# A change to a kernel

A Trainium2 kernel in raw Bass for eight cores. Each change is traced through the code before it is run; then its result is given, and at the end why.

## The inputs

From the reference program:

~~~python
kernel_name = 'mk_hybrid_d1_jaxref_1024_4c5985'
~~~

The reference program's inputs, by name, type and shape, before any split over the cores:

~~~text
L0_attn_a_x: float32 [8, 2048, 1024]
L0_attn_a_w_in: float32 [3072, 1024]
L0_attn_a_b_in: float32 [3072]
L0_attn_a_w_out: float32 [1024, 1024]
L0_attn_a_b_out: float32 [1024]
L0_attn_b_ln_g: float32 [1024]
L0_attn_b_ln_b: float32 [1024]
L0_attn_b_Wq: float32 [1024, 1024]
L0_attn_b_Wkv: float32 [1024, 128]
L0_attn_b_null_kv: float32 [2, 64]
L0_attn_b_null_attn_bias: float32 [16]
L0_attn_b_pb_w0: float32 [1, 1024]
L0_attn_b_pb_b0: float32 [1024]
L0_attn_b_pb_ln0_g: float32 [1024]
L0_attn_b_pb_ln0_b: float32 [1024]
L0_attn_b_pb_w1: float32 [1024, 1024]
L0_attn_b_pb_b1: float32 [1024]
L0_attn_b_pb_ln1_g: float32 [1024]
L0_attn_b_pb_ln1_b: float32 [1024]
L0_attn_b_pb_w2: float32 [1024, 16]
L0_attn_b_pb_b2: float32 [16]
L0_attn_b_Wo: float32 [1024, 1024]
L0_attn_b_out_ln_g: float32 [1024]
L0_attn_b_out_ln_b: float32 [1024]
L0_ffn_gate_W: float32 [1024, 8]
L0_ffn_W1: float32 [8, 1024, 512]
L0_ffn_b1: float32 [8, 512]
L0_ffn_W2: float32 [8, 512, 1024]
L0_ffn_b2: float32 [8, 1024]
L0_ffn_Ws1: float32 [1024, 512]
L0_ffn_bs1: float32 [512]
L0_ffn_Ws2: float32 [512, 1024]
L0_ffn_bs2: float32 [1024]
L0_ffn_route_scale: float32 []
~~~

## The kernel

This version passes the check below. Parts that the changes do not touch are left out, as marked.

~~~python
import contextlib
import numpy as np
import concourse.bass as bass
import concourse.mybir as mybir
from concourse.bass_utils import run_bass_kernel_spmd
F32 = mybir.dt.float32
BF16 = mybir.dt.bfloat16
AF = mybir.ActivationFunctionType
Alu = mybir.AluOpType
AX = mybir.AxisListType.X
NCORES = 8
L = 2048
D = 1024
NLT = 16
# ... lines 15 to 20 left out
TILE = [8 * (k % 3) + k // 3 for k in range(NTILE)]
NYS = 4096 + 128 * NCOL
def ts(i, n=128):
    return slice(i * n, (i + 1) * n)
def build_nc():
# ... lines 26 to 28 left out
    X = din("x", [L, D])
# ... lines 30 to 72 left out
    OUT = nc.dram_tensor("out", [L, D], F32, kind="ExternalOutput").ap()
    def dscr(name, shape, dtype=BF16):
        return nc.dram_tensor(name, shape, dtype, kind="Internal")
    WinT_b = dscr("winT_b", [24, 128, 8, 128]).ap()
    WoutT_b = dscr("woutT_b", [8, 128, 1024]).ap()
    W1_b = dscr("w1_b", [8, 128, 4, 8, 128]).ap()
    W2_b = dscr("w2_b", [8, 128, 4, 1024]).ap()
    Ws1_b = dscr("ws1_b", [128, 4, 8, 128]).ap()
    Ws2_b = dscr("ws2_b", [128, 4, 1024]).ap()
    XN = dscr("xn", [L, D]).ap()
    YS = dscr("ys", [NYS, D], F32).ap()
    TBLh = dscr("tbl", [NHEAD, TW])
    TBL = TBLh.ap()
    NBh = dscr("nullb", [NHEAD, 1], F32)
    stack = contextlib.ExitStack()
    sm = {n: stack.enter_context(nc.semaphore(n)) for n in (
        "a_exp", "a_oproj", "a_pj", "a_pjm", "a_qk", "a_ratio", "a_recip",
        "a_red", "a_res", "a_sum",
        "b_av", "b_bias_ev", "b_bias_mm", "b_bvrow", "b_exp", "b_flip",
        "b_kev", "b_lnd", "b_mul", "b_norm", "b_nullz", "b_onorm", "b_oproj",
        "b_proj", "b_qev", "b_qk", "b_rb", "b_rec", "b_res",
        "b_rstd", "b_sumsq", "b_var", "b_vev", "b_vlog",
        "b_vmm", "b_vones", "b_vrev", "b_wscaled", "c_ones", "c_rs",
        "d_cast", "d_const", "d_eb0",
        "d_ffn_cast", "d_nb", "d_out", "d_outln",
        "d_pbw1", "d_tbl", "d_wkv", "d_wo", "d_wq",
        "d_b2", "d_xn", "d_ws", "f_oh", "f_map", "f_xidx", "f_b1", "f_first", "f_gb",
        "f_gelu", "f_gext", "f_gl", "f_gsum", "f_gtr", "f_m", "f_rank",
        "f_res", "f_rt", "f_sgelu", "f_sig", "f_sres", "f_sw1", "f_sw2",
        "f_t", "f_tot", "f_totb", "f_w1", "f_w2", "f_widx", "f_xt", "f_yev",
        "ln_aggr", "ln_copy", "ln_log", "ln_norm", "ln_rstd", "ln_stats",
# ... lines 104 to 110 stand in the diff
    for n in (
        "d_w1", "d_w2", "d_xs",
    ):
        sm[n] = [stack.enter_context(nc.semaphore(f"{n}{i}"))
                 for i in range(3)]
    for n in ("d_ys", "d_yg"):
        sm[n] = [stack.enter_context(nc.semaphore(f"{n}{i}"))
                 for i in range(4)]
    sm["d_x"] = [stack.enter_context(nc.semaphore(f"d_x{i}"))
                 for i in range(4)]
    sm["d_win"] = [stack.enter_context(nc.semaphore(f"d_win{i}"))
                   for i in range(6)]
    sm["d_eb"] = [stack.enter_context(nc.semaphore(f"d_eb{i}r"))
                  for i in range(4)]
    def sbuf(name, shape, dtype):
        return stack.enter_context(nc.sbuf_tensor(name, shape, dtype))
    stream = sbuf("stream", [128, NLT, 1024], F32)
    xnT = sbuf("xnT", [128, 8, 2048], BF16)
    arA = sbuf("arA", [128, 24576], BF16)
    arB = sbuf("arB", [128, 8192], BF16)
    arC = sbuf("arC", [128, 10240], BF16)
    arD = sbuf("arD", [128, 6144], BF16)
    xn_tok = sbuf("xn_tok", [128, 2, 1024], BF16)
    ident = sbuf("identb", [128, 128], BF16)
    ident32f = sbuf("ident32f", [128, 128], F32)
    ones1 = sbuf("ones1", [1, 128], BF16)
    ones1f = sbuf("ones1f", [1, 128], F32)
    onesc = sbuf("onesc", [128, 1], BF16)
    cm8 = sbuf("cm8", [128, 1], F32)
    epsb = sbuf("epsb", [128, 1], F32)
    eps2b = sbuf("eps2b", [128, 1], F32)
    lnscr = sbuf("lnscr", [128, 12], F32)
    bnst = sbuf("bnst", [128, 4, 6], F32)
# ... lines 144 to 156 left out
    pbc = sbuf("pbc", [128, 6, 8], F32)
    pbb2c = sbuf("pbb2c", [16, 1], F32)
    lnb = sbuf("lnb", [128, 4, 16], F32)
    lnmv = sbuf("lnmv", [128, 16, 2], F32)
    onrm = lnb.ap().rearrange("p a b -> p (a b)").rearrange(
        "p (a b) -> p a b", b=4)
    Sa = sbuf("Sa", [128, 2, 64], F32)
    Ra = sbuf("Ra", [128, 2, 64], F32)
    bqk = sbuf("bqk", [128, 9], F32)
    gwt = sbuf("gwt", [128, 2, 16], F32)
    gext = sbuf("gext", [128, 16, 9], BF16)
    widx = sbuf("widx", [128, NTILE], mybir.dt.uint32)
    b1all = sbuf("b1all", [128, NTILE, 4], F32)
    routef = sbuf("routef", [128, 230], F32)
    routeb = sbuf("routeb", [128, 536], BF16)
    psA_h = stack.enter_context(nc.psum_tensor("psA", [128, 2048], F32))
    psB_h = stack.enter_context(nc.psum_tensor("psB", [128, 2048], F32))
    psA = psA_h.ap()
    psB = psB_h.ap()
    psA_bf = psA_h.ap().bitcast(BF16)
    psB_bf = psB_h.ap().bitcast(BF16)
    def cb(ar, off, shape):
        v = ar.ap()[:, off:off + int(np.prod(shape))]
        if len(shape) > 1:
            names = " ".join(f"d{i}" for i in range(len(shape)))
            v = v.rearrange(f"p ({names}) -> p {names}",
                            **{f"d{i}": s for i, s in enumerate(shape)})
        return v
    def cf(ar, off, shape):
        v = ar.ap().bitcast(F32)[:, off // 2:off // 2 + int(np.prod(shape))]
        if len(shape) > 1:
            names = " ".join(f"d{i}" for i in range(len(shape)))
            v = v.rearrange(f"p ({names}) -> p {names}",
                            **{f"d{i}": s for i, s in enumerate(shape)})
# ... lines 191 to 196 stand in the diff
    wrow = cb(arC, 0, [1024])[0:65, :]
    prow = cb(arC, 1024, [2048])[0:65, :]
    p0sq = [cb(arC, 3072, [512]), cb(arC, 3584, [512])]
    mtile = cb(arC, 4096, [512])
    rtile = cb(arC, 4608, [512])
    pmean = cf(arC, 5120, [512])
    pmsq = cf(arC, 6144, [512])
    pvar = cf(arC, 7168, [512])
    xn0 = cb(arD, 0, [4, 1024])
    onesf = cf(arD, 4096, [128])
    posc = cf(arD, 4352, [16])
    rcol = cf(arD, 4384, [6, 16])
    pco = cf(arD, 4576, [5, 8])
    pcs = cf(arD, 4656, [8])
    pc5 = cf(arD, 4672, [8])
    rowt = cb(arD, 4688, [48])
    rowst = cb(arD, 4736, [128])[0:48, :]
    w0T = cf(arD, 4864, [8])
    vT = cb(arA, 0, [8, 2048])
    qkb = cb(arA, 16384, [2, 2, 2048])
    woa = cb(arB, 0, [8, 1024])
    wring = cb(arC, 0, [6, 8, 128])
    esum = [cf(arC, 6144, [1024]), xn_tok.ap().rearrange(
        "p a c -> p (a c)").bitcast(F32)]
    swp = [cb(arB, 0, [3072]), cb(arB, 3072, [3072]), cb(arC, 0, [3072])]
    def qswap(p):
        return swp[2 if p == 7 else p % 2][:, 0:2048]
    def kswap(p):
        return swp[2 if p == 7 else p % 2][:, 2048:3072]
    escr = cb(arD, 0, [1024])
    RhT = cb(arD, 1024, [2, 128])[0:32, :, :]
# ... lines 228 to 245 left out
    xnTf = xnT.ap().rearrange("p a c -> p (a c)")
# ... lines 247 to 255 left out
    before, tbefore = routeb[:, 0:128], routeb[:, 128:256]
# ... lines 257 to 275 left out
    optT = xnT
# ... lines 277 to 313 left out
    def abank(u):
        return (psA[:, 0:1024], psA[:, 1024:2048], psB[:, 0:1024])[u % 3]
# ... lines 316 to 333 left out
    def sbank(n):
        return psA[:, (n % 2) * 1024:(n % 2) * 1024 + 1024].rearrange(
# ... lines 336 to 339 left out
    def ybank(lt):
        return (psA, psB)[lt % 4 // 2][:, ts(lt % 2, 1024)]
# ... lines 342 to 362 left out
    def ln_stats(v, st, lt):
        pa, g = lt % 2, (st - 1) * 16 + lt
        v.bn_stats(bnst[:, 2 * pa, :], stream[:, lt, 0:512])
        v.bn_stats(bnst[:, 2 * pa + 1, :],
                   stream[:, lt, 512:1024]).then_inc(sm["ln_stats"], 1)
        v.wait_ge(sm["ln_stats"], g + 1)
        v.bn_aggr(lnscr[:, 4 * pa:4 * pa + 2],
                  bnst[:, 2 * pa:2 * pa + 2, :].rearrange("p a b -> p (a b)")
                  ).then_inc(sm["ln_aggr"], 1)
    def ln_rstd(a, st, lt):
        pa, g = lt % 2, (st - 1) * 16 + lt
        a.wait_ge(sm["ln_aggr"], g + 1)
        if g >= 2:
            a.wait_ge(sm["ln_norm"], g + 15)
        a.activation(lnscr[:, 4 * pa + 2:4 * pa + 3],
                     lnscr[:, 4 * pa + 1:4 * pa + 2], AF.Ln,
                     bias=eps2b[:] if st == 2 else epsb[:],
                     scale=1.00001 if st == 2 else 1.0
                     ).then_inc(sm["ln_log"], 1)
        a.wait_ge(sm["ln_log"], g + 1)
        a.activation(lnscr[:, 4 * pa + 3:4 * pa + 4],
                     lnscr[:, 4 * pa + 2:4 * pa + 3], AF.Exp,
                     scale=-0.5).then_inc(sm["ln_rstd"], 1)
    def xrow(st, lt):
        if st == 0:
            return xn0[:, lt % 4, :]
        return xtok[:, lt, :] if st in FFN_LN else xn_tok[:, lt % 2, :]
    def ln_norm(v, st, lt):
        pa, g = lt % 2, (st - 1) * 16 + lt
        v.wait_ge(sm["ln_rstd"], g + 1)
        v.tensor_scalar(xrow(st, lt), stream[:, lt, :],
                        lnscr[:, 4 * pa:4 * pa + 1],
                        lnscr[:, 4 * pa + 3:4 * pa + 4],
                        op0=Alu.subtract, op1=Alu.mult
                        ).then_inc(sm["ln_norm"], 1)
    def ln_transpose(t, st, lt):
        base = 2048 + (lt % 2) * 1024
        t.wait_ge(sm["ln_norm"], st * 16 + lt + 1)
        for j in range(8):
            i = t.transpose(psB_bf[:, base + j * 128:base + (j + 1) * 128],
                            xrow(st, lt)[:, ts(j)], ident[:])
        i.then_inc(sm["ln_trans"], 1)
    def ln_copy(v, st, lt):
        base = 2048 + (lt % 2) * 1024
        v.wait_ge(sm["ln_trans"], st * 16 + lt + 1)
        v.tensor_copy(xnT[:, :, lt * 128:(lt + 1) * 128],
                      psB_bf[:, base:base + 1024].rearrange(
                          "p (a c) -> p a c", a=8)
                      ).then_inc(sm["ln_copy"], 1)
    def ln_vector(v, st, lts):
        ln_stats(v, st, lts[0])
        for i, lt in enumerate(lts):
            ln_norm(v, st, lt)
            if i + 1 < len(lts):
                ln_stats(v, st, lts[i + 1])
            ln_copy(v, st, lt)
    def sync_prog(e):
        for dst, src in [(w0T, PbW0T), (posc, PosC),
                         (binT[:], BinT), (b1T[:], B1T), (bs1T[:], Bs1T),
                         (rsb[:], RS), (lngT[:], LnG), (tb16[:, 2:3], NabC),
                         (pbc[:, 0, :], PbB0), (pbc[:, 1, :], PbL0G),
                         (pbc[:, 2, :], PbL0B), (pbc[:, 3, :], PbB1),
                         (pbc[:, 4, :], PbL1G), (pbc[:, 5, :], PbL1B),
                         (pbb2c[:], PbB2), (ident32f[:], Ident),
                         (routef[:], RouteF)]:
            e.dma_start(dst, src).then_inc(sm["d_const"], 16)
        e.wait_ge(sm["p_zero"], 1)
        e.wait_ge(sm["p_dve"], 11)
        for r in range(3):
# ... lines 432 to 437 stand in the diff
                e.wait_ge(sm["p_tbl"], 4)
            if 2 <= p < 7:
                e.wait_ge(sm["a_qk"], 64 * (p - 1))
            for h in range(2):
                own = slice(64 * h, 64 * h + 64)
                other = slice(64 - 64 * h, 128 - 64 * h)
                e.dma_start(qswap(p)[other, :], qkb[own, p % 2, 0, :]
                            ).then_inc(sm["d_swap"], 16)
            e.wait_ge(sm["a_pj"], A_INDEX[("proj", p, 7)] + 1)
            for h in range(2):
                own = slice(64 * h, 64 * h + 64)
                other = slice(64 - 64 * h, 128 - 64 * h)
                e.dma_start(kswap(p)[other, :].rearrange(
                    "p (a c) -> p a c", a=2),
                    qkb[own, p % 2, 1, :].rearrange(
                        "p (a b c) -> p a b c", a=2, b=2)[:, :, 1, :]
                    ).then_inc(sm["d_swap"], 16)
        sync_ffn(e, 0)
        e.wait_ge(sm["d_tbl"], 16)
        for i in range(4):
            e.wait_ge(sm["d_ys"][i], ys_loads(1, i) * 16)
        for i in range(4):
            sync_results(e, 0, i)
        e.dma_start(arA.ap()[:, EBASE:EBASE + 8192].rearrange(
            "p (h x) -> p h x", h=16),
            bass.AP(TBLh, 0, [[1, 128], [TW, 16], [1, 512]])
            ).then_inc(sm["d_eb0"], 16)
        for i in range(4, 2 * NLT):
            sync_results(e, 0, i)
        for g in range(8, NGEN):
# ... lines 468 to 476 left out
        for i in range(2 * NLT):
            sync_results(e, 1, i)
        e.wait_ge(sm["d_out"], NLT * 16)
    def sync_ffn(e, f):
# ... lines 481 to 484 left out
        for lt in range(NLT):
            e.wait_ge(sm["ln_norm"], FFN_LN[f] * 16 + lt + 1)
# ... lines 487 to 494 left out
    def gpsimd_prog(e):
        e.memset(wrow, 0.0)
        e.memset(prow, 0.0).then_inc(sm["p_zero"], 1)
        e.wait_ge(sm["p_zero"], 1)
        for r, src in enumerate([PbW0, B0R, OnesR]):
            e.dma_start(wrow[32 * r:32 * r + 1, :], src
# ... lines 501 to 506 left out
        e.dma_start(pbw1r.rearrange("p a b c -> p (a b c)"),
                    PbW1t.rearrange("p a b c -> p (a b c)")
                    ).then_inc(sm["d_pbw1"], 16)
        e.wait_ge(sm["p_texp"], 1)
        e.wait_ge(sm["p_mask"], 1)
        e.dma_start(TBL, tblsb).then_inc(sm["d_tbl"], 16)
        e.wait_ge(sm["p_max"], 3)
# ... lines 514 to 521 left out
    def gpsimd_attn_a(e):
# ... lines 523 to 526 left out
        e.wait_ge(sm["p_tbl"], 4)
# ... lines 528 to 608 left out
                    weights2(k + 2)
        results(NTILE - 1)
        if f == 0:
            gpsimd_bweights(e)
    def gpsimd_bweights(e):
        e.wait_ge(sm["f_sw2"], 16)
        e.dma_start(wq, Wqm.rearrange("a p c -> p a c")
                    ).then_inc(sm["d_wq"], 16)
        e.wait_ge(sm["f_w2"], 2 * NTILE)
        e.dma_start(wkk, Wkkt).then_inc(sm["d_wkv"], 16)
        e.dma_start(wv, Wvt).then_inc(sm["d_wkv"], 16)
    def gpsimd_attn_b(e):
        e.wait_ge(sm["b_qev"], 32)
        e.wait_ge(sm["b_vrev"], 4)
        e.wait_ge(sm["b_kev"], 4)
        e.dma_start(wores, WoM.rearrange("a p c -> p a c")
                    ).then_inc(sm["d_wo"], 16)
        e.dma_start(outg_b, OutLnG.broadcast_to([128, D])
                    ).then_inc(sm["d_outln"], 16)
        e.dma_start(outb_b, OutLnB.broadcast_to([128, D])
                    ).then_inc(sm["d_outln"], 16)
    def tensor_prog(e):
        e.wait_ge(sm["c_ones"], 1)
        e.matmul(psB[:, 0:1], ones1f[:], rsb[:], start=True, stop=True
                 ).then_inc(sm["p_pe"], 1)
        e.wait_ge(sm["c_rs"], 1)
        e.wait_ge(sm["p_dve"], 3)
        e.matmul(psB[:, 0:5], onesf, pcs[:, 0:5], start=True, stop=True
                 ).then_inc(sm["p_pe"], 1)
        e.wait_ge(sm["d_cast"], 176)
        e.wait_ge(sm["p_dve"], 10)
# ... lines 640 to 657 stand in the diff
        tensor_attn_a(e)
# ... lines 659 to 684 stand in the diff
                tensor_pos_stat(e, rc, fc - 2)
            if rc > 0 and fc % 2 == 1:
                tensor_first_ln(e, 4 * rc - 4 + fc // 2)
    def tensor_first_ln(e, lt):
        if lt >= 2:
            e.wait_ge(sm["ln_copy"], lt - 1)
# ... lines 691 to 699 stand in the diff
            e.wait_ge(sm["p_dve"], 11)
            if rc > 0:
                e.wait_ge(sm["p_post"], 3 * rc)
        e.wait_ge(sm["p_l1_ev"], rc * 8 + fc + 1)
        e.matmul(psB[:, 0:512], ones128, h0fp[rc % 2][:, fc, :],
                 start=(fc == 0), stop=(fc == 7))
        e.wait_ge(sm["p_sq"], rc * 8 + fc + 1)
        e.matmul(psB[:, 512:1024], ones128, p0sq[fc % 2],
                 start=(fc == 0), stop=(fc == 7)).then_inc(sm["p_stat"], 1)
    def tensor_attn_a(e):
        def job(kind, p, i, part=(0, 8)):
            k = A_INDEX[(kind, p, i)]
            ps = pjbank(k)
            if k >= 2 and part[0] == 0:
                e.wait_ge(sm["a_pj"], k - 1)
            if kind == "proj":
                j, lsub = 3 * p + i // 4, i % 4
                if part[0] == 0:
                    e.wait_ge(sm["d_win"][j % 6], (j // 6 + 1) * 16)
                for kk in range(*part):
                    mm = e.matmul(ps, wring[:, j % 6, kk, :],
                                  xnT[:, kk, ts(lsub, 512)],
                                  start=(kk == 0), stop=(kk == 7))
            elif kind == "ratio":
                e.wait_ge(sm["a_ratio"], p + 1)
                mm = e.transpose(ps[0:32, 0:128], Ra[:, p % 2, 0:32],
                                 ident32f[:])
            elif kind == "spread":
                e.wait_ge(sm["a_pj"], A_INDEX[("ratio", p, 0)] + 1)
                for q in range(4):
                    mm = e.matmul(ps[:, ts(q)], hsel[:, 4 * i + q, :],
# ... lines 731 to 741 left out
        e.wait_ge(sm["ln_copy"], 16)
        e.wait_ge(sm["p_tbl"], 4)
# ... lines 744 to 746 left out
        for v in range(256):
# ... lines 748 to 754 left out
            for h in range(2):
                if 2 * v + h >= 3:
                    e.wait_ge(sm["a_exp"], 2 * v + h - 2)
                own = slice(64 * h, 64 * h + 64)
                other = slice(64 - 64 * h, 128 - 64 * h)
# ... lines 760 to 770 left out
                elif jobs and jobs[0][0] == "out":
# ... lines 772 to 777 left out
        for lt in range(NLT):
            if lt % 4 == 0:
                e.wait_ge(sm["a_pj"], A_INDEX[("spread", 7, lt // 4)] + 1)
            for dc in range(2):
                n = lt * 2 + dc
                ps = (psA, psB)[n % 6 // 4][:, ts(n % 6 % 4, 512)]
# ... lines 784 to 794 left out
    def tensor_ffn(e, f):
        st = FFN_LN[f]
        def gate(lt):
            e.wait_ge(sm["ln_copy"], st * 16 + lt + 1)
            for k in range(8):
                mm = e.matmul(psB[:, ts(lt, 8)], xnT[:, k, ts(lt)],
                              gatesb[:, k, :], start=(k == 0), stop=(k == 7))
            mm.then_inc(sm["f_gl"], 1)
        def shared1(lc):
            for m in range(4):
                if lc > 0:
                    e.wait_ge(sm["f_sgelu"], f * 16 + lc * 4 - 3 + m)
                for k in range(8):
                    mm = e.matmul(psA[:, ts(m, 512)], ws1[:, m, k, :],
                                  xnT[:, k, ts(lc, 512)],
# ... lines 810 to 836 left out
        def first(j):
            e.wait_ge(sm["d_w1"][j % 3], slot_loads(f, j) * 16)
            e.wait_ge(sm["f_xt"], 2 * (f * NTILE + j) + 2)
            for m in range(4):
# ... lines 841 to 843 left out
                for k in range(8):
                    o = m * 1024 + k * 128
                    mm = e.matmul(psA[:, ts(m, 256)],
# ... lines 847 to 864 left out
        for lt in range(NLT):
# ... lines 866 to 868 left out
        gate(NLT - 1)
# ... lines 870 to 888 left out
        for lt in range(NLT):
# ... lines 890 to 910 left out
    def tensor_bproj(e, c, i):
# ... lines 912 to 918 left out
        for k in range(8):
            w = wkk[:, k, :] if i == 0 else wq[:, k, ts(i - 1)]
            mm = e.matmul(psA[:, ts(n % 4, 512)], w, xnT[:, k, ts(c, 512)],
                          start=(k == 0), stop=(k == 7))
        mm.then_inc(sm["b_proj"], 1)
    def tensor_bvalues(e, c):
        if c >= 1:
            e.wait_ge(sm["b_vev"], c)
        for j in range(4):
            for k in range(8):
                mm = e.matmul(psB[:, ts(j, 64)], xnT[:, k, ts(4 * c + j)],
# ... lines 930 to 937 left out
    def tensor_attn_b(e):
# ... lines 939 to 953 left out
        for lt in range(4):
# ... lines 955 to 957 left out
        for c in range(4):
            e.wait_ge(sm["ln_copy"], 32 + 4 * c + 4)
# ... lines 960 to 993 left out
                e.wait_ge(sm["b_exp"], n + 1)
            else:
                e.wait_ge(sm["b_mul"], r + 1)
            for h in range(2):
                if t is None:
                    mm = e.matmul(obank(g)[:, h, :], vnul[:, h, :],
                                  pnull[:, g % 2, :], start=False, stop=False)
                else:
                    a = lead(g, t)
                    mm = e.matmul(obank(g)[:, h, a:512], vA[:, t, :],
                                  pring[:, r % 4, h, a:512],
                                  start=first, stop=last)
            mm.then_inc(sm["b_av"], 1)
        for n in range(SLOT0[NGEN] + 3):
            if n < SLOT0[NGEN]:
                g, t, r = SLOTS[n]
                scores(g, n, t)
            if n >= 3:
                g, t, r = SLOTS[n - 3]
                values(g, n - 3, t, r)
        e.wait_ge(sm["d_wo"], 16)
        e.wait_ge(sm["b_exp"], SLOT0[NGEN])
        for lt in range(NLT):
            e.wait_ge(sm["b_norm"], (24, 24, NGEN - 1, NGEN)[min(lt, 3)])
            if lt >= 4:
                e.wait_ge(sm["b_onorm"], lt - 3)
            for i in range(8):
                for dc in range(2):
                    mm = e.matmul(ybank(lt)[:, ts(dc, 512)],
                                  optT[:, i, ts(lt)],
                                  wores[:, i, ts(dc, 512)],
# ... lines 1025 to 1033 stand in the diff
        e.activation(rcol[:, 2, :], rcol[:, 3, :], AF.Ln, bias=epsb[:],
                     scale=1.0).then_inc(sm["p_act"], 1)
# ... lines 1036 to 1083 stand in the diff
                     scale=1.0).then_inc(sm["p_texp"], 1)
        scalar_attn_a(e)
        scalar_ffn(e, 0)
        scalar_attn_b(e)
        scalar_ffn(e, 1)
        for lt in range(NLT):
            e.wait_ge(sm["f_res"], 16 + lt + 1)
            e.dma_start(OUT[ts(lt), :], stream[:, lt, :]
                        ).then_inc(sm["d_out"], 16)
    def scalar_pos_table(e, rc):
# ... lines 1094 to 1108 stand in the diff
            p, qt, half = v // 32, v // 2 % 16, v % 2
            col = half * 32 + h * 16 + qt
            e.wait_ge(sm["a_qk"], u + 1)
            if u % 64 == 0 and p >= 2:
                e.wait_ge(sm["a_ratio"], p - 1)
            if h == 0:
                if v >= 1:
                    e.wait_ge(sm["a_exp"], 2 * v - 1)
                e.activation(escr, abank(u), AF.Exp, bias=-CSTAB, scale=0.125,
                             accum_out=Sa[:, p % 2, col:col + 1]
                             ).then_inc(sm["a_exp"], 1)
            else:
                if v >= 2:
                    e.wait_ge(sm["a_red"], v - 1)
                e.activation(esum[v % 2], abank(u), AF.Exp, bias=-CSTAB,
                             scale=0.125).then_inc(sm["a_exp"], 1)
    def scalar_ffn(e, f):
        for lt in range(NLT):
            ln_rstd(e, FFN_LN[f], lt)
        e.wait_ge(sm["f_gl"], (f + 1) * 16)
        e.activation(rt[0].rearrange("p a b -> p (a b)"), psB[:, 0:128],
                     AF.Sigmoid).then_inc(sm["f_sig"], 1)
        for lc in range(4):
            for m in range(4):
                e.wait_ge(sm["f_sw1"], f * 16 + lc * 4 + m + 1)
                if lc >= 2:
                    e.wait_ge(sm["f_sw2"], f * 16 + (lc - 2) * 4 + 4)
                e.activation(hsh[:, lc % 2, m, :], psA[:, ts(m, 512)],
                             AF.Gelu, bias=bs1T[:, m:m + 1], scale=1.0
                             ).then_inc(sm["f_sgelu"], 1)
        e.wait_ge(sm["f_b1"], f + 1)
        for j in range(NTILE):
            for m in range(4):
# ... lines 1142 to 1144 left out
                e.activation(hd[:, j % 2, m, :], psA[:, ts(m, 256)], AF.Gelu,
                             bias=b1all[:, TILE[j], m:m + 1], scale=1.0
                             ).then_inc(sm["f_gelu"], 1)
    def scalar_attn_b(e):
        for lt in range(4):
            ln_rstd(e, 2, lt)
        e.wait_ge(sm["b_bias_ev"], 1)
        for c in range(4):
            for i in range(1, 9):
# ... lines 1154 to 1157 left out
                e.activation(qT[:, i - 1, ts(c, 512)], psA[:, ts(n % 4, 512)],
                             AF.Identity, bias=bqk[:, i - 1:i], scale=1.0
# ... lines 1160 to 1162 left out
        def reciprocals(g):
            e.wait_ge(sm["b_av"], SLOT0[g + 1])
            ob = obank(g).rearrange("p h x -> p (h x)")
            e.activation(lnden, ob[64:128, :], AF.Ln
# ... lines 1167 to 1170 left out
            e.activation(recip, lnden, AF.Exp, scale=-1.0
                         ).then_inc(sm["b_rec"], 1)
        for g in range(NGEN):
            p = g % 8
            for n, t, r in slots(g):
                e.wait_ge(sm["b_qk"], n + 1)
                if t is None:
                    if g >= 2:
                        e.wait_ge(sm["b_av"], SLOT0[g - 2] + 2)
                    e.activation(pnull[0:2, g % 2, :], sbank(n)[0:2, 0, :],
                                 AF.Exp, bias=nb2[:, p:p + 1], scale=0.125
                                 ).then_inc(sm["b_exp"], 1)
                else:
# ... lines 1184 to 1186 left out
                    e.activation(ering[:, r % 3, :, a:512],
                                 sbank(n)[:, :, a:512], AF.Exp, bias=-CSTAB,
                                 scale=0.125).then_inc(sm["b_exp"], 1)
# ... lines 1190 to 1192 left out
        def rstd(lt):
            e.wait_ge(sm["b_var"], 2 * lt + 2)
            e.activation(onrm[:, lt, 3:4], onrm[:, lt, 2:3], AF.Ln,
                         bias=epsb[:], scale=1.0).then_inc(sm["b_vlog"], 1)
            e.wait_ge(sm["b_vlog"], lt + 1)
            e.activation(onrm[:, lt, 2:3], onrm[:, lt, 3:4], AF.Exp,
                         scale=-0.5).then_inc(sm["b_rstd"], 1)
        for lt in range(NLT):
# ... lines 1201 to 1203 left out
            e.activation(biased[:, 0:1024], ybank(lt), AF.Identity,
                         scale=1.0 / 1024.0, accum_out=onrm[:, lt, 0:1]
# ... lines 1206 to 1208 left out
            e.activation(biased[:, 1024:2048], ybank(lt), AF.Square,
# ... lines 1210 to 1213 left out
        rstd(NLT - 1)
    def vector_prog(e):
        for t, val in [(ones1, 1.0), (onesc, 1.0), (cm8, -CSTAB),
                       (epsb, 1e-5), (eps2b, 1e-10)]:
# ... lines 1218 to 1223 left out
        b0T = pbc[:, 0, :]
# ... lines 1225 to 1231 left out
                        ).then_inc(sm["p_dve"], 1)
        e.memset(onesf, 1.0).then_inc(sm["p_dve"], 1)
        e.wait_ge(sm["p_pe"], 2)
        e.tensor_scalar(pc5[:, 0:5], psB[:, 0:5], 1.0 / 1024.0, None,
                        op0=Alu.mult)
        e.tensor_scalar(pc5[:, 5:6], psB[:, 1:2], 2.0 / 1024.0, None,
                        op0=Alu.mult).then_inc(sm["p_dve"], 1)
        e.wait_ge(sm["p_dve"], 4)
        e.tensor_scalar(rcol[:, 0, :], posc, pc5[:, 3:4], pc5[:, 4:5],
                        op0=Alu.mult, op1=Alu.add)
        e.tensor_scalar(rcol[:, 1, :], posc, pc5[:, 0:1], pc5[:, 5:6],
                        op0=Alu.mult, op1=Alu.add).then_inc(sm["p_dve"], 1)
        e.wait_ge(sm["p_dve"], 5)
        e.tensor_tensor(rcol[:, 2, :], rcol[:, 1, :], posc, Alu.mult)
        e.tensor_tensor(rcol[:, 5, :], rcol[:, 0, :], rcol[:, 0, :], Alu.mult
                        ).then_inc(sm["p_dve"], 1)
        e.wait_ge(sm["p_dve"], 6)
        e.tensor_scalar(rcol[:, 1, :], rcol[:, 2, :], pc5[:, 2:3], None,
                        op0=Alu.add).then_inc(sm["p_dve"], 1)
        e.wait_ge(sm["p_dve"], 7)
        e.tensor_tensor(rcol[:, 3, :], rcol[:, 1, :], rcol[:, 5, :],
                        Alu.subtract).then_inc(sm["p_dve"], 1)
        e.wait_ge(sm["p_dve"], 8)
        e.tensor_scalar(rcol[:, 3, :], rcol[:, 3, :], 0.0, None, op0=Alu.max
                        ).then_inc(sm["p_dve"], 1)
        e.wait_ge(sm["p_act"], 2)
        e.tensor_tensor(rowt[:, 0:16], posc, rcol[:, 4, :], Alu.mult)
        e.tensor_copy(rowt[:, 16:32], rcol[:, 4, :])
        e.scalar_tensor_tensor(rowt[:, 32:48], rcol[:, 0, :], -1.0,
                               rcol[:, 4, :], op0=Alu.mult, op1=Alu.mult
                               ).then_inc(sm["p_dve"], 1)
# ... lines 1263 to 1282 stand in the diff
        e.wait_ge(sm["p_max"], 1)
        e.tensor_scalar(tb16[:, 1:2], tb16[:, 0:1], -1.0, None, op0=Alu.mult
                        ).then_inc(sm["p_max"], 1)
        e.wait_ge(sm["p_max"], 2)
        e.tensor_scalar(tb16[:, 3:4], tb16[:, 2:3], tb16[:, 1:2], -CSTAB,
                        op0=Alu.add, op1=Alu.add).then_inc(sm["p_max"], 1)
        e.memset(tblsb[:, 0:127], 0.0)
        e.memset(tblsb[:, 2175:2176], 0.0).then_inc(sm["p_mask"], 1)
        vector_attn_a(e)
        vector_ffn(e, 0)
        vector_attn_b(e)
        vector_ffn(e, 1)
        for lt in range(NLT):
# ... lines 1296 to 1301 stand in the diff
                e.wait_ge(sm["p_silu1"], (rc - 2) * 8 + fc + 1)
            e.tensor_scalar(h0[:, fc, :],
                            psA[:, 1024 + (fc % 2) * 512:
# ... lines 1305 to 1317 stand in the diff
        e.tensor_scalar(mtile, psB[:, 0:512], 1.0 / 1024.0, None,
                        op0=Alu.mult).then_inc(sm["p_post"], 1)
        e.wait_ge(sm["p_post"], 3 * rc + 1)
        e.tensor_tensor(pmsq, pmean, pmean, Alu.mult).then_inc(sm["p_post"], 1)
        e.wait_ge(sm["p_post"], 3 * rc + 2)
        if rc > 0:
            e.wait_ge(sm["p_mrstd"], rc)
# ... lines 1325 to 1341 stand in the diff
            ps = pjbank(k)
            e.wait_ge(sm["a_pjm"], k + 1)
            if kind == "proj":
                j, lsub = 3 * p + i // 4, i % 4
                if j % 3 < 2 and p >= 2:
                    e.wait_ge(sm["a_qk"], (p - 1) * 64)
                dst = (vT[:, p, ts(lsub, 512)] if j % 3 == 2
                       else qkb[:, p % 2, j % 3, ts(lsub, 512)])
                o = e.tensor_scalar(dst, ps, binT[:, j:j + 1], None,
                                    op0=Alu.add)
            elif kind == "ratio":
                o = e.tensor_copy(RhT[:, p % 2, :], ps[0:32, 0:128])
            elif kind == "spread":
                dst = vT[:, p, ts(i, 512)]
                o = e.tensor_tensor(dst, dst, ps, Alu.mult)
            else:
                dst = stream[:, i // 2, ts(i % 2, 512)]
                o = e.scalar_tensor_tensor(dst, ps, 1.0, dst, op0=Alu.mult,
                                           op1=Alu.add)
            o.then_inc(sm["a_pj"], 1)
        e.wait_ge(sm["d_tbl"], 16)
        for kind, p, i in A_HEAD:
            job(kind, p, i)
        for v in range(256):
            p, qt, half = v // 32, v // 2 % 16, v % 2
            for kind, jp, i in a_jobs(v):
                job(kind, jp, i)
            col = half * 32 + 16 + qt
            e.wait_ge(sm["a_exp"], 2 * v + 2)
            e.tensor_reduce(Sa[:, p % 2, col:col + 1], esum[v % 2],
                            axis=AX, op=Alu.add).then_inc(sm["a_red"], 1)
# ... lines 1373 to 1385 left out
        for n in range(32):
            ps = (psA, psB)[n % 6 // 4][:, ts(n % 6 % 4, 512)]
            dst = stream[:, n // 2, ts(n % 2, 512)]
# ... lines 1389 to 1392 left out
    def vector_route(e, f):
# ... lines 1394 to 1445 left out
        done(e.tensor_scalar(phi, phi, 12582912.0, 12582912.0,
                             op0=Alu.add, op1=Alu.subtract))
# ... lines 1448 to 1509 left out
    def vector_ffn(e, f):
        ln_vector(e, FFN_LN[f], list(range(NLT)))
# ... lines 1512 to 1515 left out
        for lt in range(NLT):
            e.wait_ge(sm["f_sw2"], f * 16 + lt + 1)
            for dc in range(2):
                o = stream[:, lt, ts(dc, 512)]
# ... lines 1520 to 1549 left out
    def vector_combine(e, f, lt):
        for c in range(2):
# ... lines 1552 to 1555 left out
            op = e.scalar_tensor_tensor(
                stream[:, lt, :], yg[i % 4], gwt[:, c, lt:lt + 1],
                stream[:, lt, :], op0=Alu.mult, op1=Alu.add)
# ... lines 1559 to 1579 left out
    def vector_attn_b(e):
# ... lines 1581 to 1594 left out
        for lt in range(NLT):
            ln_norm(e, 2, lt)
            if lt + 1 < NLT:
# ... lines 1598 to 1606 left out
            ln_copy(e, 2, lt)
# ... lines 1608 to 1623 left out
        for g in range(NGEN):
# ... lines 1625 to 1627 left out
            for n, t, r in slots(g):
# ... lines 1629 to 1639 left out
                if g >= 1 and t == 3:
                    if 8 <= g < 8 + NLT:
                        o = stream[:, g - 8, :]
# ... lines 1643 to 1648 left out
        def variance(lt):
# ... lines 1650 to 1654 left out
            e.scalar_tensor_tensor(o[:, 2:3], o[:, 1:2], 1.0 / 1024.0,
                                   o[:, 3:4], op0=Alu.mult, op1=Alu.subtract
                                   ).then_inc(sm["b_var"], 1)
        for lt in range(NLT):
# ... lines 1659 to 1663 left out
            e.scalar_tensor_tensor(yw, ybank(lt), onrm[:, lt, 0:1], outg_b,
                                   op0=Alu.subtract, op1=Alu.mult
                                   ).then_inc(sm["b_onorm"], 1)
            if lt + 1 < NLT:
# ... lines 1668 to 1671 left out
            e.scalar_tensor_tensor(stream[:, lt, :], yw, onrm[:, lt, 2:3],
                                   stream[:, lt, :], op0=Alu.mult,
# ... lines 1674 to 1798 left out
~~~

## The check

Each version is built for the chip and then run in the instruction-level simulator with its race detector on. The run must end, and the outputs must be finite and agree with the reference within bounds. A version can fail by a data race, a semaphore race, a deadlock, NaN or inf, wrong values, a read of memory that it has not written, or a refusal by the build. The simulator fills memory that was never written with NaN and refuses most reads of bytes that still belong to an earlier tile.

## Change 1, to the kernel above

~~~diff
--- before.py
+++ after.py
@@ -104,7 +104,7 @@
         "ln_trans", "p_center", "p_l0", "p_l1",
         "p_l1_ev", "p_l2", "p_lnst",
         "p_act", "p_dve", "p_pe", "d_aw",
-        "p_mask", "p_max", "p_mlog", "p_mrstd", "p_norm", "p_post",
+        "p_lnag", "p_lnm", "p_mask", "p_max", "p_mlog", "p_mrstd", "p_norm", "p_post",
         "p_silu0", "p_silu1", "p_sq", "p_stat", "p_tbl", "p_texp", "p_zero",
         "d_prow", "d_swap",
     )}
@@ -191,6 +191,8 @@
         return v
     xh1 = cb(arA, 0, [2, 8, 512])
     pbw1r = cb(arA, 8192, [8, 8, 128])
+    def xh(rc):
+        return xnT[:, :, 1536:2048] if rc == 2 else xh1[:, rc % 3, :, :]
     tblsb = cb(arA, 16384, [TW])[0:16, :]
     tbl32 = cf(arA, 20480, [2048])[0:16, :]
     h0fp = [cb(arB, 0, [8, 512]), cb(arB, 4096, [8, 512])]
@@ -432,6 +434,10 @@
             e.dma_start(prow[32 * r:32 * r + 1, :],
                         rowst[16 * r:16 * r + 16, :]
                         ).then_inc(sm["d_prow"], 16)
+        e.wait_ge(sm["d_pbw1"], 16)
+        for lt in range(NLT):
+            e.dma_start(stream[:, lt, :], X[ts(lt), :]
+                        ).then_inc(sm["d_x"][lt // 4], 16)
         for p in range(8):
             e.wait_ge(sm["a_pj"], A_INDEX[("proj", p, 3)] + 1)
             if p == 0:
@@ -640,18 +646,15 @@
         e.transpose(psB_bf[0:48, 1024:1152], rowt, ident[:]
                     ).then_inc(sm["p_pe"], 1)
         e.wait_ge(sm["d_prow"], 48)
-        tensor_pos_l0(e, 0, range(8))
+        for fc in range(8):
+            tensor_pos_l0(e, 0, fc)
         e.wait_ge(sm["d_pbw1"], 16)
         for rc in range(4):
             tensor_pos_l1(e, rc)
+            tensor_pos_stat(e, rc, 6)
+            tensor_pos_stat(e, rc, 7)
             if rc > 0:
                 tensor_pos_l2(e, rc - 1)
-            if rc < 3:
-                tensor_pos_l0(e, rc + 1, range(0, 2))
-            tensor_pos_stat(e, rc, 6)
-            tensor_pos_stat(e, rc, 7)
-            if rc < 3:
-                tensor_pos_l0(e, rc + 1, range(2, 8))
         for lt in range(12, 16):
             tensor_first_ln(e, lt)
         tensor_pos_l2(e, 3)
@@ -659,26 +662,28 @@
         tensor_ffn(e, 0)
         tensor_attn_b(e)
         tensor_ffn(e, 1)
-    def tensor_pos_l0(e, rc, fcs):
-        if rc > 1:
-            e.wait_ge(sm["p_tbl"], rc - 1)
-        for fc in fcs:
-            n = rc * 8 + fc
-            if n >= 2:
-                e.wait_ge(sm["p_silu0"], n - 1)
-            e.matmul(psA[:, ts(fc % 2, 512)], wrow[:, ts(fc)],
-                     prow[:, ts(rc, 512)], start=True, stop=True
-                     ).then_inc(sm["p_l0"], 1)
+    def tensor_pos_l0(e, rc, fc):
+        n = rc * 8 + fc
+        if rc == 3 and fc == 0:
+            e.wait_ge(sm["p_tbl"], 1)
+        if n >= 2:
+            e.wait_ge(sm["p_silu0"], n - 1)
+        e.matmul(psA[:, ts(fc % 2, 512)], wrow[:, ts(fc)],
+                 prow[:, ts(rc, 512)], start=True, stop=True
+                 ).then_inc(sm["p_l0"], 1)
     def tensor_pos_l1(e, rc):
-        e.wait_ge(sm["p_silu0"], rc * 8 + 8)
         for fc in range(8):
             n = rc * 8 + fc
+            if rc < 3:
+                tensor_pos_l0(e, rc + 1, fc)
+            if fc == 0:
+                e.wait_ge(sm["p_silu0"], rc * 8 + 8)
             if n >= 2:
                 e.wait_ge(sm["p_l1_ev"], n - 1)
             for k in range(8):
                 i = e.matmul(psA[:, 1024 + (fc % 2) * 512:
                                  1536 + (fc % 2) * 512],
-                             pbw1r[:, fc, k, :], xh1[:, rc % 2, k, :],
+                             pbw1r[:, fc, k, :], xh(rc)[:, k, :],
                              start=(k == 0), stop=(k == 7))
             i.then_inc(sm["p_l1"], 1)
             if fc >= 2:
@@ -691,9 +696,13 @@
         ln_transpose(e, 0, lt)
     def tensor_pos_l2(e, rc):
         e.wait_ge(sm["p_silu1"], rc * 8 + 8)
+        if rc < 2:
+            e.wait_ge(sm["p_silu0"], rc * 8 + 24)
+        else:
+            e.wait_ge(sm["p_tbl"], rc)
         for k in range(8):
             i = e.matmul(psA[0:16, 0:512], pbw2[:, k, :],
-                         xh1[:, rc % 2, k, :], start=(k == 0), stop=(k == 7))
+                         xh(rc)[:, k, :], start=(k == 0), stop=(k == 7))
         i.then_inc(sm["p_l2"], 1)
     def tensor_pos_stat(e, rc, fc):
         if fc == 0:
@@ -1025,9 +1034,6 @@
                                   start=(i == 0), stop=(i == 7))
             mm.then_inc(sm["b_oproj"], 1)
     def scalar_prog(e):
-        for lt in range(NLT):
-            e.dma_start(stream[:, lt, :], X[ts(lt), :]
-                        ).then_inc(sm["d_x"][lt // 4], 16)
         e.wait_ge(sm["d_const"], 17 * 16)
         e.wait_ge(sm["c_ones"], 1)
         e.wait_ge(sm["p_dve"], 9)
@@ -1036,48 +1042,30 @@
         e.wait_ge(sm["p_act"], 1)
         e.activation(rcol[:, 4, :], rcol[:, 2, :], AF.Exp, scale=-0.5
                      ).then_inc(sm["p_act"], 1)
-        scalar_pos_silu0(e, 0)
+        for fc in range(8):
+            scalar_pos_silu0(e, 0, fc)
         for rc in range(4):
-            h0 = h0fp[rc % 2]
+            if rc > 0:
+                scalar_pos_rstd(e, rc - 1)
             for fc in range(8):
+                if rc < 3:
+                    scalar_pos_silu0(e, rc + 1, fc)
+                if rc > 0:
+                    scalar_pos_silu1(e, rc - 1, fc)
                 e.wait_ge(sm["p_l1_ev"], rc * 8 + fc + 1)
                 if rc * 8 + fc >= 2:
                     e.wait_ge(sm["p_stat"], rc * 8 + fc - 1)
-                e.activation(p0sq[fc % 2], h0[:, fc, :], AF.Square
+                e.activation(p0sq[fc % 2], h0fp[rc % 2][:, fc, :], AF.Square
                              ).then_inc(sm["p_sq"], 1)
+                if rc > 0 and fc % 2 == 0:
+                    scalar_first_norm(e, 4 * rc - 4 + fc // 2)
             if rc > 0:
                 scalar_pos_table(e, rc - 1)
-            if rc == 0:
-                e.wait_ge(sm["p_lnst"], 17)
-                e.activation(lnb[:, 0, :], lnmv[:, :, 1], AF.Ln, bias=epsb[:],
-                             scale=1.0).then_inc(sm["p_act"], 1)
-                e.wait_ge(sm["p_act"], 3)
-                e.activation(lnb[:, 1, :], lnb[:, 0, :], AF.Exp, scale=-0.5
-                             ).then_inc(sm["p_act"], 1)
-            if rc < 3:
-                scalar_pos_silu0(e, rc + 1)
-            e.wait_ge(sm["p_lnst"], 18)
-            for lt in range(4 * rc, 4 * rc + 4):
-                if lt >= 4:
-                    e.wait_ge(sm["ln_trans"], lt - 3)
-                e.activation(xrow(0, lt), stream[:, lt, :], AF.Identity,
-                             bias=lnb[:, 2, lt:lt + 1],
-                             scale=lnb[:, 1, lt:lt + 1]
-                             ).then_inc(sm["ln_norm"], 1)
-            e.wait_ge(sm["p_post"], 3 * rc + 3)
-            if rc > 0:
-                e.wait_ge(sm["p_norm"], rc * 8)
-            e.activation(pvar, pvar, AF.Ln, bias=epsb[:], scale=1.0
-                         ).then_inc(sm["p_mlog"], 1)
-            e.wait_ge(sm["p_mlog"], rc + 1)
-            e.activation(rtile, pvar, AF.Exp, scale=-0.5
-                         ).then_inc(sm["p_mrstd"], 1)
-            for fc in range(8):
-                e.wait_ge(sm["p_norm"], rc * 8 + fc + 1)
-                e.activation(xh1[:, rc % 2, fc, :], h0[:, fc, :], AF.Silu,
-                             bias=pbc[:, 5, fc:fc + 1],
-                             scale=pbc[:, 4, fc:fc + 1]
-                             ).then_inc(sm["p_silu1"], 1)
+        scalar_pos_rstd(e, 3)
+        for fc in range(8):
+            scalar_pos_silu1(e, 3, fc)
+            if fc % 2 == 1:
+                scalar_first_norm(e, 12 + fc // 2)
         scalar_pos_table(e, 3)
         e.wait_ge(sm["p_max"], 2)
         e.activation(tblsb[:, 127:2175], tbl32, AF.Exp, bias=tb16[:, 1:2],
@@ -1094,15 +1082,41 @@
         e.wait_ge(sm["p_l2"], rc + 1)
         e.activation(tbl32[:, ts(rc, 512)], psA[0:16, 0:512], AF.Identity,
                      bias=pbb2c[0:16, :], scale=1.0).then_inc(sm["p_tbl"], 1)
-    def scalar_pos_silu0(e, rc):
-        if rc >= 2:
-            e.wait_ge(sm["p_l2"], rc - 1)
-        for fc in range(8):
-            e.wait_ge(sm["p_l0"], rc * 8 + fc + 1)
-            e.activation(xh1[:, rc % 2, fc, :], psA[:, ts(fc % 2, 512)],
-                         AF.Silu, bias=pbc[:, 2, fc:fc + 1],
-                         scale=pbc[:, 1, fc:fc + 1]
-                         ).then_inc(sm["p_silu0"], 1)
+    def scalar_pos_silu0(e, rc, fc):
+        if rc == 3 and fc == 0:
+            e.wait_ge(sm["p_l2"], 1)
+        e.wait_ge(sm["p_l0"], rc * 8 + fc + 1)
+        e.activation(xh(rc)[:, fc, :], psA[:, ts(fc % 2, 512)],
+                     AF.Silu, bias=pbc[:, 2, fc:fc + 1],
+                     scale=pbc[:, 1, fc:fc + 1]).then_inc(sm["p_silu0"], 1)
+    def scalar_pos_silu1(e, rc, fc):
+        e.wait_ge(sm["p_norm"], rc * 8 + fc + 1)
+        e.activation(xh(rc)[:, fc, :], h0fp[rc % 2][:, fc, :], AF.Silu,
+                     bias=pbc[:, 5, fc:fc + 1], scale=pbc[:, 4, fc:fc + 1]
+                     ).then_inc(sm["p_silu1"], 1)
+    def scalar_pos_rstd(e, rc):
+        g = slice(4 * rc, 4 * rc + 4)
+        e.wait_ge(sm["p_lnag"], rc + 1)
+        e.activation(lnb[:, 0, g], lnmv[:, g, 1], AF.Ln, bias=epsb[:],
+                     scale=1.0).then_inc(sm["p_act"], 1)
+        e.wait_ge(sm["p_post"], 3 * rc + 3)
+        if rc > 0:
+            e.wait_ge(sm["p_norm"], rc * 8)
+        e.activation(pvar, pvar, AF.Ln, bias=epsb[:], scale=1.0
+                     ).then_inc(sm["p_mlog"], 1)
+        e.wait_ge(sm["p_mlog"], rc + 1)
+        e.activation(rtile, pvar, AF.Exp, scale=-0.5
+                     ).then_inc(sm["p_mrstd"], 1)
+        e.wait_ge(sm["p_act"], 3 + 2 * rc)
+        e.activation(lnb[:, 1, g], lnb[:, 0, g], AF.Exp, scale=-0.5
+                     ).then_inc(sm["p_act"], 1)
+    def scalar_first_norm(e, lt):
+        e.wait_ge(sm["p_lnm"], lt // 4 + 1)
+        if lt >= 4:
+            e.wait_ge(sm["ln_trans"], lt - 3)
+        e.activation(xrow(0, lt), stream[:, lt, :], AF.Identity,
+                     bias=lnb[:, 2, lt:lt + 1], scale=lnb[:, 1, lt:lt + 1]
+                     ).then_inc(sm["ln_norm"], 1)
     def scalar_attn_a(e):
         for u in range(512):
             v, h = u // 2, u % 2
@@ -1263,20 +1277,13 @@
         e.wait_ge(sm["p_pe"], 3)
         e.tensor_copy(rowst, psB_bf[0:48, 1024:1152]
                       ).then_inc(sm["p_dve"], 1)
-        for lt in range(NLT):
-            pa = lt % 2
-            if lt % 4 == 0:
-                e.wait_ge(sm["d_x"][lt // 4], 64)
-            e.bn_stats(bnst[:, 2 * pa, :], stream[:, lt, 0:512])
-            e.bn_stats(bnst[:, 2 * pa + 1, :], stream[:, lt, 512:1024]
-                       ).then_inc(sm["p_lnst"], 1)
-            e.wait_ge(sm["p_lnst"], lt + 1)
-            i = e.bn_aggr(lnmv[:, lt, :],
-                          bnst[:, 2 * pa:2 * pa + 2, :]
-                          .rearrange("p a b -> p (a b)"))
-        i.then_inc(sm["p_lnst"], 1)
         for rc in range(4):
             vector_pos_mid(e, rc)
+        vector_pos_post(e, 3)
+        for fc in range(8):
+            vector_pos_norm(e, 3, fc)
+        for lt in range(12, 16):
+            ln_copy(e, 0, lt)
         e.wait_ge(sm["p_tbl"], 4)
         e.tensor_reduce(tb16[:, 0:1], tbl32, axis=AX, op=Alu.max
                         ).then_inc(sm["p_max"], 1)
@@ -1296,6 +1303,8 @@
             vector_combine(e, 1, lt)
     def vector_pos_mid(e, rc):
         h0 = h0fp[rc % 2]
+        if rc > 0:
+            vector_pos_post(e, rc - 1)
         for fc in range(8):
             e.wait_ge(sm["p_l1"], rc * 8 + fc + 1)
             if rc >= 2:
@@ -1305,13 +1314,25 @@
                                 1536 + (fc % 2) * 512],
                             pbc[:, 3, fc:fc + 1], None, op0=Alu.add
                             ).then_inc(sm["p_l1_ev"], 1)
-            if rc > 0 and fc % 2 == 1:
-                ln_copy(e, 0, 4 * rc - 4 + fc // 2)
-        if rc == 0:
-            e.wait_ge(sm["p_act"], 4)
-            e.scalar_tensor_tensor(lnb[:, 2, :], lnmv[:, :, 0], -1.0,
-                                   lnb[:, 1, :], op0=Alu.mult, op1=Alu.mult
-                                   ).then_inc(sm["p_lnst"], 1)
+            if rc > 0:
+                vector_pos_norm(e, rc - 1, fc)
+            if fc % 2 == 1:
+                vector_first_stats(e, 4 * rc + fc // 2)
+                if rc > 0:
+                    ln_copy(e, 0, 4 * rc - 4 + fc // 2)
+    def vector_first_stats(e, lt):
+        pa = lt % 2
+        if lt % 4 == 0:
+            e.wait_ge(sm["d_x"][lt // 4], 64)
+        e.bn_stats(bnst[:, 2 * pa, :], stream[:, lt, 0:512])
+        e.bn_stats(bnst[:, 2 * pa + 1, :], stream[:, lt, 512:1024]
+                   ).then_inc(sm["p_lnst"], 1)
+        e.wait_ge(sm["p_lnst"], lt + 1)
+        i = e.bn_aggr(lnmv[:, lt, :], bnst[:, 2 * pa:2 * pa + 2, :]
+                      .rearrange("p a b -> p (a b)"))
+        if lt % 4 == 3:
+            i.then_inc(sm["p_lnag"], 1)
+    def vector_pos_post(e, rc):
         e.wait_ge(sm["p_stat"], rc * 8 + 8)
         e.tensor_scalar(pmean, psB[:, 0:512], 1.0 / 1024.0, None,
                         op0=Alu.mult)
@@ -1325,17 +1346,19 @@
         e.scalar_tensor_tensor(pvar, psB[:, 512:1024], 1.0 / 1024.0, pmsq,
                                op0=Alu.mult, op1=Alu.subtract
                                ).then_inc(sm["p_post"], 1)
-        for fc in range(8):
-            e.tensor_tensor(h0[:, fc, :], h0[:, fc, :], mtile, Alu.subtract
-                            ).then_inc(sm["p_center"], 1)
-        if rc == 3:
-            for lt in range(12, 16):
-                ln_copy(e, 0, lt)
-        e.wait_ge(sm["p_mrstd"], rc + 1)
-        for fc in range(8):
-            e.wait_ge(sm["p_center"], rc * 8 + fc + 1)
-            e.tensor_tensor(h0[:, fc, :], h0[:, fc, :], rtile, Alu.mult
-                            ).then_inc(sm["p_norm"], 1)
+    def vector_pos_norm(e, rc, fc):
+        h0, g = h0fp[rc % 2], slice(4 * rc, 4 * rc + 4)
+        e.tensor_tensor(h0[:, fc, :], h0[:, fc, :], mtile, Alu.subtract
+                        ).then_inc(sm["p_center"], 1)
+        if fc == 0:
+            e.wait_ge(sm["p_mrstd"], rc + 1)
+            e.wait_ge(sm["p_act"], 4 + 2 * rc)
+            e.scalar_tensor_tensor(lnb[:, 2, g], lnmv[:, g, 0], -1.0,
+                                   lnb[:, 1, g], op0=Alu.mult, op1=Alu.mult
+                                   ).then_inc(sm["p_lnm"], 1)
+        e.wait_ge(sm["p_center"], rc * 8 + fc + 1)
+        e.tensor_tensor(h0[:, fc, :], h0[:, fc, :], rtile, Alu.mult
+                        ).then_inc(sm["p_norm"], 1)
     def vector_attn_a(e):
         def job(kind, p, i):
             k = A_INDEX[(kind, p, i)]
~~~

### Trace

1. The hunks, in diff order.
 - Semaphores `p_lnag` and `p_lnm` are added.
 - `xh(rc)` is added: slots 0, 1 and 0 of `xh1` for rc 0, 1, 3, and `xnT[:, :, 1536:2048]` for rc 2.
 - The 16 X loads move from `scalar_prog` to the sync queue, after the `prow` loads and `wait_ge(d_pbw1, 16)`.
 - On PE, l0 of the next chunk is interleaved per fc into l1, stat 6 and 7 go before l2, and l2 gets new waits.
 - On ACT, silu0(rc+1), silu1(rc-1), Square and first_norm interleave. The LN rstd is split into four groups.
 - On DVE, post and norm move one chunk later, and the LN statistics are spread over the fc loop.

2. X loads. `d_x[lt // 4]` gets 4 × 16 = 64, and `vector_first_stats` waits 64 at lt 0, 4, 8, 12. Could sync stall ahead of them? It waits `p_dve` 11, whose producers on DVE precede `vector_pos_mid` and read no X, and `d_pbw1`, which PE also needs before l1. The full count per semaphore is what the Trainium skill asks before DMA data is used. A few gpsimd lines before the `d_pbw1` DMA are left out. ACT reads `stream` only after `p_lnm`, which DVE raises after the d_x wait. Closed.

3. Who uses each xh slot? silu0(1) writes slot 1, unused before. silu0(3) writes slot 0, whose last readers are l1(0) and l2(0). `if rc == 3 and fc == 0: e.wait_ge(sm["p_l2"], 1)` covers l2(0), and l1(0) is earlier on PE. silu1(rc) overwrites xh(rc) in place after `p_norm`. That follows post(rc), which waits `p_stat` rc*8+8; stat follows l1_ev of fc 7, so every l1(rc) read is done. l2(rc) waits `p_silu1` rc*8+8.

4. Chunk 2 in xnT columns 1536 to 2047. ln_copy(lt) writes columns lt*128 on; lt 0 to 11 end at 1535. Does ln_copy(12) overwrite xh(2) before l2(2) has read it? PE order in the rc=3 trip is l1(3), stat 6, stat 7, l2(2), then first_ln(12). ln_copy(12) waits `ln_trans` 13. The Trainium skill says matmuls start and complete in program order on PE, so that count implies l2(2) is finished. l2(2) itself waits `p_silu1` 24, which orders the ACT writes too. The write to xnT precedes its l1 read by `p_silu0` 24.

5. psA bank 0 is shared by l0 at even fc and by l2. l2(0) comes after l0(2,7) and waits `p_silu0` 0*8+24 = 24, so all silu0(2) reads are done. l0(3,0) waits `p_tbl` 1, so table(0) has read l2(0). l2(1) waits `p_silu0` 32. l2(2) waits `p_tbl` 2 and l2(3) waits 3. Within l0, n=8 waits `p_silu0` 7, which is the reader of n=6 in the same bank. Banks 2 and 3 are guarded by `p_l1_ev` n-1; bank conflicts find no opening here.

6. psB. stat(rc,0) waits `p_post` 3*rc, after the post instructions have read banks 4 and 5. The transposes use bf16 base 2048 or 3072, banks 6 and 7, guarded by ln_copy lt-1.

7. Deadlock, first trip rc=0. PE l0(1,0) waits 7, met by silu0(0,*). l1(0,0) waits `p_silu0` 8. At fc=2, l0(1,2) waits 9, which ACT gives at fc=0; stat(0,0) waits Square 1, also at ACT fc=0. ACT fc=2 waits `p_l0` 11, issued at the start of PE fc=2, and `p_stat` 1 from that trip's end. DVE at odd fc needs only d_x. Progress holds.

8. Trip rc=1. DVE post(0) needs `p_stat` 8. ACT rstd(0) needs `p_lnag` 1 (lt 3, given in rc=0) and `p_post` 3. silu0(2,0) needs `p_l0` 17, silu1(0,0) needs `p_norm` 1. DVE gives it after `p_l1` 9, `p_mrstd` 1 and `p_act` 4. first_norm(0) follows Square at fc=0; PE's first_ln(0) at fc=1 waits `ln_norm` 1; DVE's ln_copy(0) at fc=1 follows it. ACT fc=6 waits `p_stat` 13, which is stat(1,4), issued at PE fc=6. No cycle.

9. Trip rc=2. PE l0(3,0) needs table(0), which ACT issues before rstd(1), after `p_l2` 1. l2(0) needed silu1(0,7) and silu0(2,7), both in ACT's rc=1 loop. rstd(1) needs `p_post` 6, `p_norm` 8 and `p_lnag` 2, all earlier. post(1) waits `p_mrstd` 1, already given.

10. The tail. ACT runs table(2), needing l2(2), then rstd(3) with `p_post` 12, `p_norm` 24, `p_lnag` 4. silu1(3,fc) needs norms 25 to 32; DVE issues all eight before ln_copy(12). first_norm(15) needs `ln_trans` 12, already met in rc=3. first_ln(14) waits `ln_copy` 13, DVE's next work. l2(3) waits `p_silu1` 32 and `p_tbl` 3. It ends.

11. `p_act`: it stands at 2 before the loop. rstd(rc) raises it to 3+2rc and 4+2rc, so the Ln result is waited for by `3 + 2 * rc` before Exp, and DVE waits `4 + 2 * rc` for `lnb[:, 1, g]`. lnmv reads: `p_lnag` sits on the last aggr of a group, behind the other three on the in-order queue, and aggr itself waits its `p_lnst`. DVE's own lnmv read follows `p_act`, which follows `p_lnag`. The old values 17 and 18 of `p_lnst` have no printed waiter left.

12. h0, mtile, rtile. center(rc,fc) follows post, whose `p_stat` wait covers Square and stat reads, and whose `p_post` wait covers mtile. The multiply waits `p_center` and, from fc 0, `p_mrstd`. rtile is rewritten only after `p_norm` rc*8. h0fp[rc%2] of chunk rc is written after `p_silu1` (rc-2)*8+fc+1, which the previous ACT trip gives. xn0 rows recycle after `ln_trans` lt-3. The DVE Skill hazard of a same-engine read-after-write is met by those waits.

13. Operands: ACT and DVE write bf16 to SBUF and read fp32 PSUM; the strided xnT slice has a unit inner step and is a plain matmul operand of 512 columns. No space is added. Later aliases such as `wring` or `vT` start behind `p_tbl` 4, which follows l2(3) and every silu1.

14. The riskiest new access is chunk 2's use of xnT under the later ln_copy(12..15); `ln_trans` on transposes behind l2(2) closes it. The interleaved order shows no cycle. Forecast: the version should pass, with residual risk in left-out lines.

Verdict before the run: it passes the check (chance of passing: 88 in 100).

### Result

The version passed the check.

## Why change 1 passed

A near version deadlocked:

~~~text
DeadlockException: Deadlock detected!
simulate(): machine quiescent with 5 timeline(s) still parked — deadlock:
  Core 0: ACT waits for PE, PE waits for ACT.
  Core 0: ACT is stuck at I-15936 (EventSemaphore, just before kernel.py:1089): p_l0 (Sem191) is 16 and must be >= 17. PE I-192 (Matmult, kernel.py:671) would add 1, but comes 2 instructions after I-190, where PE is stuck; 15 more instructions would add to it.
  Core 0: PE is stuck at I-190 (EventSemaphore, just before kernel.py:671): p_tbl (Sem212) is 0 and must be >= 1. ACT I-16001 (Activation, kernel.py:1083) would add 1, but comes 65 instructions after I-15936, where ACT is stuck; 3 more instructions would add to it.
[cut]
~~~

From that version to this one:

~~~diff
--- before.py
+++ after.py
@@ -193,5 +193,5 @@
     pbw1r = cb(arA, 8192, [8, 8, 128])
     def xh(rc):
-        return xnT[:, :, 1536:2048] if rc == 2 else xh1[:, rc % 2, :, :]
+        return xnT[:, :, 1536:2048] if rc == 2 else xh1[:, rc % 3, :, :]
     tblsb = cb(arA, 16384, [TW])[0:16, :]
     tbl32 = cf(arA, 20480, [2048])[0:16, :]
@@ -665,6 +665,6 @@
     def tensor_pos_l0(e, rc, fc):
         n = rc * 8 + fc
-        if rc > 1 and fc == 0:
-            e.wait_ge(sm["p_tbl"], rc - 1)
+        if rc == 3 and fc == 0:
+            e.wait_ge(sm["p_tbl"], 1)
         if n >= 2:
             e.wait_ge(sm["p_silu0"], n - 1)
@@ -699,6 +699,6 @@
         if rc < 2:
             e.wait_ge(sm["p_silu0"], rc * 8 + 24)
-        elif rc == 2:
-            e.wait_ge(sm["p_silu0"], 32)
+        else:
+            e.wait_ge(sm["p_tbl"], rc)
         for k in range(8):
             i = e.matmul(psA[0:16, 0:512], pbw2[:, k, :],
@@ -1085,5 +1085,5 @@
     def scalar_pos_silu0(e, rc, fc):
         if rc == 3 and fc == 0:
-            e.wait_ge(sm["p_l2"], 2)
+            e.wait_ge(sm["p_l2"], 1)
         e.wait_ge(sm["p_l0"], rc * 8 + fc + 1)
         e.activation(xh(rc)[:, fc, :], psA[:, ts(fc % 2, 512)],
~~~

The deciding rule comes from the code and the message: a counted wait is dead when its only producer sits on the other queue behind an instruction that needs this queue's next increment. The riskiest place is the interleaved l0.

In the near version `if rc > 1 and fc == 0:` made l0(2,0) wait `p_tbl` 1. That increment comes from table(0), which ACT issues after its whole rc=1 loop. The loop opens with silu0(2,0), which waits `p_l0` 17, and l0(2,0) is matmul 17. The message shows this: `p_l0` is 16, `p_tbl` is 0, and each producer lies behind the other queue's stall.

The passing line `if rc == 3 and fc == 0:` drops that wait. It is not needed there, since l2(0) now follows all of l0(2) on PE. l0(3,0) does follow l2(0) in psA's first bank, and table(0) precedes ACT's rc=2 trip, so its wait can be met.

With `rc % 2`, chunk 3 shared a slot with chunk 1 and silu0(3,0) waited `p_l2` 2. l2(1) is issued after l1(2), whose l0(3,2) needs `p_silu0` 25, that is silu0(3,0) itself: a second cycle, not run. `rc % 3` puts chunk 3 in chunk 0's slot, and `p_l2` 1 suffices.

On a chip. No chip run of this version is shown, and a pass in the simulator leaves that open.

The trace in hindsight. No step that decides the result is false. One clause of step 7 is too narrow: "DVE at odd fc needs only d_x" leaves out `p_l1`, which DVE waits for at every fc; PE's l1 of that fc gives it, so progress still holds. Steps 8 and 9 decided it: silu0(2,0) needs `p_l0` 17 with no table wait in front of l0(2,0), and table(0) is issued before the ACT trip that needs l0(3,0). Steps 3 and 5 close the slot and bank reuse behind that order. The recounts agree: `p_silu0` 24 and 32 before l2(0) and l2(1), `p_stat` 13 at ACT fc=6, `p_act` 3+2rc and 4+2rc. The pass settles step 2's doubt over the left-out gpsimd lines before the `d_pbw1` DMA, and the left-out-line risk named in step 14, as far as the simulator goes.

To carry over. When a stage is moved ahead by one chunk on two queues, recheck each old cross-queue wait: find the producer's new place and confirm that nothing before it on that queue needs the waiting instruction. Then confirm that the buffer slot chosen is freed by an event that comes early enough.
